# A change to a kernel

A Trainium2 kernel in raw Bass. Each change is traced through the code before it is run; then its result is given, and at the end why.

## The inputs

From the reference program:

~~~python
kernel_name = 'mk_gnn_resnorm_d4_gnn_r32_f0b73e'
~~~

The reference program's inputs, by name, type and shape:

~~~text
x: float32 [3125, 128]
src: int32 [100000]
dst: int32 [100000]
edge_attr_32: float32 [100000, 32]
edge_type_9: int32 [100000]
edge_weight: float32 [100000]
L0_gnn_W1: float32 [128, 128]
L0_gnn_b1: float32 [128]
L0_gnn_W2: float32 [128, 128]
L0_gnn_b2: float32 [128]
L1_gnn_Wq: float32 [128, 128]
L1_gnn_bq: float32 [128]
L1_gnn_Wk: float32 [128, 128]
L1_gnn_bk: float32 [128]
L1_gnn_Wv: float32 [128, 128]
L1_gnn_bv: float32 [128]
L1_gnn_We: float32 [32, 128]
L1_gnn_Wskip: float32 [128, 128]
L1_gnn_bskip: float32 [128]
L1_gnn_W1: float32 [128, 128]
L1_gnn_b1: float32 [128]
L1_gnn_W2: float32 [128, 128]
L1_gnn_b2: float32 [128]
L3_gnn_weights: float32 [3, 18, 128, 128]
L3_gnn_biases: float32 [3, 18, 128]
~~~

## The kernel

This version passes the check below. Parts that the changes do not touch are left out, as marked.

~~~python
from contextlib import ExitStack
import numpy as np
import concourse.bass as bass
from concourse import mybir
ALU = mybir.AluOpType
ACT = mybir.ActivationFunctionType
F32 = mybir.dt.float32
I32 = mybir.dt.int32
AX = mybir.AxisListType
P = 128
D = 128
N = 3125
E = 100000
BLOCKS = -(-N // P)
ROWS = BLOCKS * P
TILES = -(-E // P)
EDGES = TILES * P
PAD_NODE = ROWS - 1
CHUNK = 5
CHUNKS = BLOCKS // CHUNK
CW = CHUNK * D
PAIRS = TILES + BLOCKS - 1
GROUP = 8
ROUNDS = -(-PAIRS // (2 * GROUP))
PAIRS_PAD = ROUNDS * 2 * GROUP
PAIR_BLOCKS = -(-PAIRS_PAD // P)
PAIR_COLS = PAIR_BLOCKS * P
HEADS = 4
HEAD = D // HEADS
EDGE_DIM = 32
AW = D + HEADS
RELATIONS = 9
RW = 2 * RELATIONS * D
REC = 4
# ... lines 35 to 38 left out
BANK = 512
assert BLOCKS % CHUNK == 0 and TILES % (2 * SCAT) == 0
class Memory:
    spent = []
    def __init__(self, nc, stack):
        self.nc, self.stack = nc, stack
    @classmethod
    def clear(cls, nc):
        nc.clear_and_free_semaphores(cls.spent)
        nc.all_engine_barrier()
        cls.spent = []
    def sb(self, name, shape, dt=F32):
        return self.stack.enter_context(self.nc.sbuf_tensor(name, shape, dt))
    def sem(self, name):
        s = self.nc.alloc_semaphore(name)
        Memory.spent.append(s)
        return s
class Chain:
    def __init__(self, eng, sem, start=0):
        self.eng, self.sem, self.start, self.n = eng, sem, start, 0
# ... lines 59 to 72 left out
        filled, loaded, placed = m.sem("filled"), m.sem("loaded"), m.sem("placed")
        consts, packed, counted, summed, flagged, stored = (m.sem(n) for n in (
            "consts", "packed", "counted", "fall_sum", "flagged", "rec_stored"))
# ... lines 76 to 80 left out
        block = stack.enter_context(nc.Block())
# ... lines 82 to 117 left out
        def _(act):
            act.dma_start(dram["attr"][0:E, :].rearrange("(a n) d -> a (n d)", a=16),
                          edge_attr.rearrange("(a n) d -> a (n d)", a=16)).then_inc(moved, 16)
            act.wait_ge(filled, 7)
            act.dma_start(dram["attr"][E:EDGES, :], S["zero"][0:EDGES - E, 0:EDGE_DIM]).then_inc(moved, 16)
            act.wait_ge(moved, 32)
# ... lines 124 to 139 left out
            link(dve.tensor_copy(flag_f[:, :], S["ps"][0:1, 0:1]))
            dve.tensor_copy(S["flag"][:, :], flag_f[:, :]).then_inc(flagged, 1)
        @block.tensor
        def _(pe):
            pe.wait_ge(counted, 1)
            pe.wait_ge(placed, 4)
            pe.matmul(S["ps"][:, 0:1], S["ones"][:, :], nfall[:, :], start=True, stop=True).then_inc(summed, 1)
# ... lines 147 to 162 left out
        block = stack.enter_context(nc.Block())
# ... lines 164 to 180 left out
                step(dve.tensor_tensor(first[:, :], S["ps"][:, 0:1], total[:, :], ALU.add))
                step(dve.tensor_tensor(total[:, :], S["ps"][:, 1:2], total[:, :], ALU.add))
# ... lines 183 to 190 left out
        def _(pe):
            with pe.Fori(0, keys) as i:
                pe.wait_ge(ranked, i + 1)
                last = rank[:, TILES - 1:TILES]
                pe.matmul(S["ps"][:, 0:1], S["strict"][:, :], last, start=True, stop=True)
                pe.matmul(S["ps"][:, 1:2], S["ones"][:, :], last, start=True, stop=True).then_inc(prefixed, 1)
def scatter_records(nc, S, name, target, attr_from=None, attr_to=None):
# ... lines 198 to 202 left out
        copied = [m.sem(f"{name}_copied{h}") for h in range(2)]
# ... lines 204 to 207 left out
        block = stack.enter_context(nc.Block())
# ... lines 209 to 239 left out
            def _(act):
                act.dma_start(attr_from.rearrange("(a n) d -> a (n d)", a=P), attr_to.rearrange("(a n) d -> a (n d)", a=P)).then_inc(aside, 16)
            @block.sync
            def _(sp):
                sp.wait_ge(aside, 16)
                whole = attr_from.rearrange("(p c) d -> p c d", p=P)
                def one_round(i, again):
                    for h in range(2):
                        if again:
                            sp.wait_ge(sent[h], i * per)
                        sp.dma_start(feats[:, h * SCAT * EDGE_DIM:(h + 1) * SCAT * EDGE_DIM].rearrange("p (c d) -> p c d", d=EDGE_DIM),
                                     whole[:, bass.ds(i * (2 * SCAT) + h * SCAT, SCAT), :]).then_inc(fetched[h], 16)
                one_round(0, False)
                with sp.Fori(1, SCAT_ROUNDS) as i:
                    one_round(i, True)
def staircase(nc, S, dram, name, records, node_field, outputs, rows_out=False):
    with ExitStack() as stack:
        m = Memory(nc, stack)
        rows = m.sb(name + "_rows", [P, PAIR_BLOCKS, P * REC])
# ... lines 259 to 273 left out
        ready, counted, summed, tiled, got, stepped = (m.sem(name + n) for n in (
            "_iota", "_counted", "_sum", "_tiled", "_got", "_stepped"))
        order, built, turned, stored = (m.sem(name + n) for n in ("_order", "_built", "_turned", "_stored"))
        fields = rows[:, :, :].rearrange("p b (e r) -> p b e r", r=REC)
        block = stack.enter_context(nc.Block())
        n_rows = 2 if rows_out else 0
        @block.gpsimd
        def _(pool):
            pool.iota(pair[:, :], pattern=[[P, PAIR_BLOCKS]], base=0, channel_multiplier=1,
                      allow_small_or_imprecise_dtypes=True).then_inc(ready, 1)
            pool.iota(bnum[:, :], pattern=[[1, BLOCKS - 1]], base=1, channel_multiplier=0,
                      allow_small_or_imprecise_dtypes=True).then_inc(ready, 1)
            pool.wait_ge(tiled, 1)
            whole = records.rearrange("(t e) r -> t (e r)", e=P)
            for c in range(PAIR_BLOCKS):
                pool.indirect_dma_start(out=rows[:, c, :], out_offset=None, in_=whole,
                                        in_offset=bass.IndirectOffsetOnAxis(ap=tile_i[:, c:c + 1], axis=0)).then_inc(got, 16)
# ... lines 291 to 306 left out
        def _(dve):
# ... lines 308 to 314 left out
            link(dve.tensor_copy(count_i[:, :], S["ps"][:, 0:BLOCKS - 1]))
# ... lines 316 to 339 left out
            for n, (array, what) in enumerate([(S[name + "_loc"], None)] + outputs):
                if what is not None:
                    field, mult, add, cap = what
# ... lines 343 to 353 left out
                link(dve.tensor_copy(array[:, :], S["ps"][:, 0:PAIR_COLS]))
        @block.tensor
        def _(pe):
            pe.wait_ge(counted, 1)
            pe.matmul(S["ps"][:, 0:BLOCKS - 1], S["ones"][:, :], count[:, :], start=True, stop=True).then_inc(summed, 1)
            for n in range(1 + len(outputs)):
                pe.wait_ge(built, n_rows + n + 1)
                for c in range(PAIR_BLOCKS):
                    last = pe.transpose(S["ps"][:, c * P:(c + 1) * P], wide[:, c, :], S["ident"][:, :])
                last.then_inc(turned, 1)
# ... lines 364 to 366 left out
    _, values = nc.values_load_multi_w_load_instructions(
        S[name + "_steps"][0:1, bass.ds(start + base, GROUP)], engines=[eng], min_val=0, max_val=limits[table],
        skip_runtime_bounds_check_because="counts of blocks and tiles, capped when they were made")
    return values
def gather_sum(nc, S, tag, name, table, index, weight=None, degree=False, fresh=True):
    width = AW if degree else D
    with ExitStack() as stack:
        m = Memory(nc, stack)
        got = m.sb(tag + "_got", [P, 2, GROUP, AW])
        hot = m.sb(tag + "_hot", [P, 2, GROUP, P])
        cur = m.sb(tag + "_cur", [P, 2 * GROUP], I32)
        landed, copied, summed, added, heated = ([m.sem(f"{tag}_{n}{h}") for h in range(2)] for n in (
            "landed", "copied", "summed", "added", "hot"))
        acc_order, hot_order, cleared = m.sem(tag + "_acc"), m.sem(tag + "_hot"), m.sem(tag + "_cleared")
        sums, loc = S["sums"], S[name + "_loc"]
        block = stack.enter_context(nc.Block())
        @block.gpsimd
        def _(pool):
            with pool.Fori(0, ROUNDS) as i:
                for h in range(2):
                    pool.wait_ge(summed[h], i + 1)
                    pool.nop(nofuse=True)
                    pool.tensor_copy(cur[:, h * GROUP:(h + 1) * GROUP],
                                     index[:, bass.ds(i * (2 * GROUP) + h * GROUP, GROUP)]).then_inc(copied[h], 1)
                    pool.wait_ge(copied[h], i + 1)
                    pool.nop(nofuse=True)
                    for j in range(GROUP):
                        c = h * GROUP + j
                        pool.indirect_dma_start(out=got[:, h, j, 0:D], out_offset=None, in_=table,
                                                in_offset=bass.IndirectOffsetOnAxis(ap=cur[:, c:c + 1], axis=0)).then_inc(landed[h], 16)
# ... lines 397 to 412 left out
                    one = dve.tensor_tensor(hot[:, h], S["col"][:, :].unsqueeze(1).to_broadcast([P, GROUP, P]),
                                            loc[:, bass.ds(start, GROUP)].unsqueeze(2).to_broadcast([P, GROUP, P]), ALU.is_equal)
# ... lines 415 to 429 left out
        def _(pe):
# ... lines 431 to 434 left out
            with pe.Fori(0, ROUNDS) as i:
                for h in range(2):
# ... lines 437 to 439 left out
                    for j, part in enumerate(pairs_of(S["ps"], h, width)):
                        last = pe.matmul(part, hot[:, h, j, :], got[:, h, j, 0:width], start=True, stop=True)
                    last.then_inc(summed[h], 1)
def layer_norm(dve, link, S, rooted, root_of, t, out_of):
    for b in range(CHUNK):
        last = dve.bn_stats(S["stats"][:, b, :], t[:, b * D:(b + 1) * D])
    link(last)
    dve.nop(nofuse=True)
    for b in range(CHUNK):
        last = dve.bn_aggr(S["moments"][:, b, :], S["stats"][:, b, :])
# ... lines 450 to 453 left out
    for b in range(CHUNK):
        last = dve.tensor_scalar(out_of(b), t[:, b * D:(b + 1) * D], S["moments"][:, b, 0:1],
# ... lines 456 to 459 left out
def load_weights(nc, S, dram, w):
    with ExitStack() as stack:
        m = Memory(nc, stack)
        raw = m.sb("raw_w12", [P, 2, D])
        blank, raw_in, in_place, turned, kept = m.sem("w_blank"), m.sem("raw_in"), m.sem("w_in_place"), m.sem("w_turned"), m.sem("w_kept")
        block = stack.enter_context(nc.Block())
# ... lines 466 to 489 left out
        def _(pe):
            pe.wait_ge(raw_in, 32)
            for k in range(2):
                last = pe.transpose(S["ps"][:, k * D:(k + 1) * D], raw[:, k, :], S["ident"][:, :])
            last.then_inc(turned, 1)
        @block.vector
        def _(dve):
            dve.memset(S["w_e"][:, :], 0.0).then_inc(blank, 1)
            dve.wait_ge(turned, 1)
            dve.tensor_copy(S["w_l0"][:, :], S["ps"][:, 0:2 * D]).then_inc(kept, 1)
            dve.wait_ge(kept, 1)
def mlp_layer(nc, S, dram, tag, first):
    with ExitStack() as stack:
# ... lines 503 to 513 left out
        averaged, turned, kept, hidden, active, product, biased, gelued, rooted, order, normed, saved = (
            m.sem(f"{tag}_{n}") for n in ("averaged", "turned", "kept", "hidden", "active", "product", "biased",
                                          "gelued", "rooted", "order", "normed", "saved"))
        ps, half = S["ps"], CW // 2
# ... lines 518 to 523 left out
        block = stack.enter_context(nc.Block())
        @block.vector
        def _(dve):
            with dve.Fori(0, CHUNKS) as i:
                link = Chain(dve, order, i * STEPS)
                sums = chunk_of(S["sums"], i, AW).rearrange("p (b w) -> p b w", w=AW)
# ... lines 530 to 543 left out
                add = dve.tensor_tensor(t[:, :].rearrange("p (b d) -> p b d", d=D),
# ... lines 545 to 554 left out
                last = layer_norm(dve, link, S, rooted, i + 1, t,
# ... lines 556 to 560 left out
        def _(pe):
            with pe.Fori(0, CHUNKS) as i:
                pe.wait_ge(averaged, i + 1)
                for b in range(CHUNK):
                    last = pe.transpose(ps[:, b * D:(b + 1) * D], agg[:, b * D:(b + 1) * D], S["ident"][:, :])
                last.then_inc(turned, 1)
                pe.wait_ge(kept, i + 1)
                for a in range(2):
                    last = pe.matmul(up[:, a, :], w1, agg_t[:, a * half:(a + 1) * half], start=True, stop=True)
                last.then_inc(hidden, 1)
                pe.wait_ge(active, i + 1)
                for b in range(CHUNK):
                    last = pe.matmul(ps[:, 4 * BANK + b * D:4 * BANK + (b + 1) * D], hid_t[:, b * D:(b + 1) * D], w2,
                                     start=True, stop=True)
                last.then_inc(product, 1)
        @block.scalar
        def _(act):
            with act.Fori(0, CHUNKS) as i:
                act.wait_ge(turned, i + 1)
                act.activation(agg_t[:, :], ps[:, 0:CW], ACT.Copy).then_inc(kept, 1)
                act.wait_ge(hidden, i + 1)
                act.activation(hid_t[:, :].rearrange("p (a n) -> p a n", a=2), up,
                               ACT.Relu if first else ACT.Gelu_apprx_tanh, bias=b1).then_inc(active, 1)
                if not first:
                    act.wait_ge(biased, i + 1)
                    act.activation(t2[:, :], t[:, :], ACT.Gelu_apprx_tanh).then_inc(gelued, 1)
                act.wait_ge(S["var_ready"], i + 1)
                act.activation(S["root"][:, :], S["var"][:, :], ACT.Sqrt).then_inc(rooted, 1)
        if not first:
            @block.sync
            def _(sp):
                with sp.Fori(0, CHUNKS) as i:
                    sp.wait_ge(normed, i + 1)
                    sp.dma_start(dram["x2"][bass.ds(i * (CHUNK * P), CHUNK * P), :].rearrange("(b p) d -> p b d", p=P),
                                 chunk_of(S["x"], i).rearrange("p (b d) -> p b d", d=D)).then_inc(saved, 16)
                sp.wait_ge(saved, 16 * CHUNKS)
def project(nc, S, dram):
    with ExitStack() as stack:
        m = Memory(nc, stack)
        xs, x_t = m.sb("qkv_xs", [P, CW]), m.sb("qkv_xT", [P, CW])
        kv = m.sb("qkv_kv", [P, CHUNK, 2 * D])
        staged, turned, kept, product, split, saved = (m.sem("qkv_" + n) for n in (
            "staged", "turned", "kept", "product", "split", "saved"))
        ps = S["ps"]
        outs = ps[:, 2 * BANK:(2 + CHUNK) * BANK].rearrange("p (b n) -> p b n", b=CHUNK)
        block = stack.enter_context(nc.Block())
        @block.scalar
        def _(act):
            with act.Fori(0, CHUNKS) as i:
                act.wait_ge(split, i * 3 + 1)
                act.nop(nofuse=True)
                act.activation(xs[:, :], chunk_of(S["x"], i), ACT.Copy).then_inc(staged, 1)
                act.wait_ge(turned, i + 1)
                act.activation(x_t[:, :], ps[:, 0:CW], ACT.Copy).then_inc(kept, 1)
        @block.tensor
        def _(pe):
            with pe.Fori(0, CHUNKS) as i:
                pe.wait_ge(staged, i + 1)
                for b in range(CHUNK):
                    last = pe.transpose(ps[:, b * D:(b + 1) * D], xs[:, b * D:(b + 1) * D], S["ident"][:, :])
                last.then_inc(turned, 1)
                pe.wait_ge(kept, i + 1)
                for b in range(CHUNK):
                    last = pe.matmul(outs[:, b, :], x_t[:, b * D:(b + 1) * D], S["w_qkvs"][:, :], start=True, stop=True)
                last.then_inc(product, 1)
        @block.vector
        def _(dve):
            dve.sem_inc(split, 1)
            dve.sem_inc(saved, 16)
            with dve.Fori(0, CHUNKS) as i:
                dve.wait_ge(product, i + 1)
                for dest, lo, hi in ((chunk_of(S["q"], i).rearrange("p (b d) -> p b d", d=D), 0, D), (kv[:, :, :], D, 3 * D),
                                     (chunk_of(S["skip"], i).rearrange("p (b d) -> p b d", d=D), 3 * D, 4 * D)):
                    if hi - lo > D:
                        dve.wait_ge(saved, (i + 1) * 16)
                    dve.tensor_tensor(dest, outs[:, :, lo:hi],
                                      S["b_row"][:, lo:hi].unsqueeze(1).to_broadcast([P, CHUNK, hi - lo]), ALU.add).then_inc(split, 1)
        @block.sync
        def _(sp):
            with sp.Fori(0, CHUNKS) as i:
                sp.wait_ge(split, i * 3 + 4)
                sp.dma_start(dram["kv"][bass.ds(i * (CHUNK * P), CHUNK * P), :].rearrange("(b p) d -> p b d", p=P),
# ... lines 643 to 764 stand in the diff
    with ExitStack() as stack:
        m = Memory(nc, stack)
        turn = m.sb("mx_turn", [P, HR, P])
        node = m.sb("mx_node", [P, L])
        node_b = m.sb("mx_before", [P, L])
        node_a = m.sb("mx_after", [P, L])
        loc = m.sb("mx_loc", [P, L])
        bad = m.sb("mx_bad", [P, L])
        score = m.sb("mx_score", [P, HEADS, L])
        top = m.sb("mx_top", [P, HEADS, L])
        both = m.sb("mx_both", [P, L])
        ends = m.sb("mx_ends", [P, 2 * HEADS])
        anyc = m.sb("mx_any", [P, 1])
        over = m.sb("mx_over", [HEADS, 2, P])
        cross = m.sb("mx_cross", [HEADS, P + 1])
        into = m.sb("mx_into", [P, HEADS])
        front = m.sb("mx_front", [1, 1])
        turned, kept, stored, loaded, order, asked, told, ready, exped, done = (m.sem("mx_" + n) for n in (
            "turned", "kept", "stored", "loaded", "order", "asked", "told", "ready", "exped", "done"))
        fronted = m.sem("mx_fronted")
        ps = S["ps"]
        HALF_T = 14
        block = stack.enter_context(nc.Block())
        flat_alpha = dram["alpha"].rearrange("h b e -> h (b e)")
        flat_loc = dram["loc"].rearrange("b e -> (b e)")
        @block.tensor
        def _(pe):
            for n in range(HR):
                h, c = divmod(n, PAIR_BLOCKS)
                if n >= 4:
                    pe.wait_ge(kept, n - 3)
                pe.transpose(ps[:, (n % 4) * BANK:(n % 4) * BANK + P], S["alpha"][:, h, c * P:(c + 1) * P], S["ident"][:, :]).then_inc(turned, 1)
            for way in range(2):
                pe.wait_ge(asked, 2 * way + 1)
                pe.transpose(ps[0:HEADS, 4 * BANK:4 * BANK + P], ends[:, 0:HEADS], S["ident"][:, :])
                pe.transpose(ps[0:HEADS, 4 * BANK + P:4 * BANK + 2 * P], ends[:, HEADS:2 * HEADS], S["ident"][:, :]).then_inc(told, 1)
                pe.wait_ge(asked, 2 * way + 2)
                src = cross[:, 0:P] if way == 0 else cross[:, 1:P + 1]
                pe.transpose(ps[:, 5 * BANK:5 * BANK + HEADS], src, S["ident"][0:HEADS, 0:HEADS]).then_inc(told, 1)
            for n in range(HR):
                h, c = divmod(n, PAIR_BLOCKS)
                if n == 0:
                    pe.wait_ge(loaded, 16 * (4 + HEADS + HR))
                if n >= 4:
                    pe.wait_ge(done, n - 3)
                pe.transpose(ps[:, (n % 4) * BANK:(n % 4) * BANK + P], turn[:, n, :], S["ident"][:, :]).then_inc(turned, 1)
        @block.scalar
        def _(act):
            for n in range(HR):
                act.wait_ge(turned, n + 1)
                act.activation(turn[:, n, :], ps[:, (n % 4) * BANK:(n % 4) * BANK + P], ACT.Copy,
                               scale=float(HEAD) ** -0.5).then_inc(kept, 1)
            for h in range(HEADS):
                act.wait_ge(ready, h + 1)
                act.activation(score[:, h, :], score[:, h, :], ACT.Exp).then_inc(exped, 1)
            for n in range(HR):
                h, c = divmod(n, PAIR_BLOCKS)
                act.wait_ge(turned, HR + n + 1)
                act.activation(S["alpha"][:, h, c * P:(c + 1) * P], ps[:, (n % 4) * BANK:(n % 4) * BANK + P], ACT.Copy).then_inc(done, 1)
            act.wait_ge(done, HR)
        @block.sync
        def _(sp):
            sp.wait_ge(fronted, 1)
            sp.dma_start(dram["node"][0:1].rearrange("(a n) -> a n", a=1), front[:, :]).then_inc(stored, 16)
            for h in range(HEADS):
                sp.wait_ge(kept, (h + 1) * PAIR_BLOCKS)
                sp.dma_start(dram["alpha"][h].rearrange("(c p) e -> p c e", p=P),
                             turn[:, h * PAIR_BLOCKS:(h + 1) * PAIR_BLOCKS, :]).then_inc(stored, 16)
            sp.wait_ge(stored, 16 * (1 + HEADS))
# ... lines 834 to 836 left out
            for h in range(HEADS):
                sp.dma_start(score[:, h, :], flat_alpha[h, 0:P * L].rearrange("(p c) -> p c", p=P)).then_inc(loaded, 16)
            for h in range(HEADS):
                sp.wait_ge(exped, h + 1)
                sp.dma_start(flat_alpha[h, 0:P * L].rearrange("(p c) -> p c", p=P), score[:, h, :]).then_inc(stored, 16)
            sp.wait_ge(stored, 16 * (1 + 2 * HEADS))
            for h in range(HEADS):
                for c in range(PAIR_BLOCKS):
                    sp.dma_start(turn[:, h * PAIR_BLOCKS + c, :], dram["alpha"][h, c * P:(c + 1) * P, :]).then_inc(loaded, 16)
        @block.vector
        def _(dve):
            link = Chain(dve, order)
            dve.memset(front[:, :], -1.0).then_inc(fronted, 1)
            dve.wait_ge(loaded, 16 * (4 + HEADS))
            link(dve.tensor_scalar(bad[:, :], loc[:, :], 0.0, None, ALU.is_lt))
            link(dve.tensor_scalar(loc[:, :], loc[:, :], float(P), None, ALU.is_ge))
            link(dve.tensor_tensor(bad[:, :], bad[:, :], loc[:, :], ALU.add))
            for h in range(HEADS):
                link(dve.scalar_tensor_tensor(score[:, h, :], bad[:, :], -BIG, score[:, h, :], ALU.mult, ALU.add))
            link(dve.tensor_tensor(node_b[:, :], node_b[:, :], node[:, :], ALU.not_equal))
            link(dve.tensor_tensor(node_a[:, :], node_a[:, :], node[:, :], ALU.not_equal))
            for way, edge in enumerate((node_b, node_a)):
                link(dve.tensor_reduce(anyc[:, :], edge[:, :], AX.X, ALU.max))
                link(dve.tensor_scalar_mul(edge[:, :], edge[:, :], -BIG))
                link(dve.tensor_scalar_mul(ends[:, HEADS:2 * HEADS], anyc[:, :].to_broadcast([P, HEADS]), -BIG))
                src = score if way == 0 else top
                def run(a):
                    return a if way == 0 else a[:, ::-1]
                edge_last = L - 1 if way == 0 else 0
                for h in range(HEADS):
                    link(dve.tensor_tensor_scan(run(both[:, :]), run(edge[:, :]), run(src[:, h, :]), -BIG, ALU.add, ALU.max))
                    link(dve.tensor_copy(ends[:, h:h + 1], both[:, edge_last:edge_last + 1]))
                dve.engine_nop().then_inc(asked, 1)
                dve.wait_ge(told, 2 * way + 1)
                link(dve.tensor_copy(over[:, :, :], ps[0:HEADS, 4 * BANK:4 * BANK + 2 * P].rearrange("p (a n) -> p a n", a=2)))
                if way == 0:
                    link(dve.memset(cross[:, 0:1], -BIG))
                    link(dve.tensor_tensor_scan(cross[:, 1:P + 1], over[:, 1, :], over[:, 0, :], -BIG, ALU.add, ALU.max))
                else:
                    link(dve.memset(cross[:, P:P + 1], -BIG))
                    link(dve.tensor_tensor_scan(cross[:, 0:P][:, ::-1], over[:, 1, ::-1], over[:, 0, ::-1], -BIG, ALU.add, ALU.max))
                dve.engine_nop().then_inc(asked, 1)
                dve.wait_ge(told, 2 * way + 2)
                link(dve.tensor_copy(into[:, :], ps[:, 5 * BANK:5 * BANK + HEADS]))
                for h in range(HEADS):
                    dest = top[:, h, :] if way == 0 else both[:, :]
                    link(dve.tensor_tensor_scan(run(dest), run(edge[:, :]), run(src[:, h, :]), into[:, h:h + 1], ALU.add, ALU.max))
                    if way == 1:
                        link(dve.tensor_tensor(score[:, h, :], score[:, h, :], both[:, :], ALU.subtract))
                        dve.engine_nop().then_inc(ready, 1)
def weigh_values(nc, S, dram):
    with ExitStack() as stack:
        m = Memory(nc, stack)
# ... lines 890 to 944 stand in the diff
def residual_norm(nc, S, dram, tag, light, out=None):
    with ExitStack() as stack:
        m = Memory(nc, stack)
        t = m.sb(tag + "_t", [P, CW])
        S["stats"] = m.sb(tag + "_stats", [P, CHUNK, 6])
        S["moments"] = m.sb(tag + "_moments", [P, CHUNK, 2])
        S["var"], S["root"], S["rstd"] = (m.sb(tag + n, [P, CHUNK]) for n in ("_var", "_root", "_rstd"))
        S["var_ready"] = m.sem(tag + "_varready")
        rooted, order, normed, saved = (m.sem(f"{tag}_{n}") for n in ("rooted", "order", "normed", "saved"))
        STEPS = 5 if light else 4
        block = stack.enter_context(nc.Block())
        @block.vector
        def _(dve):
            tv = t[:, :].rearrange("p (b d) -> p b d", d=D)
            with dve.Fori(0, CHUNKS) as i:
                link = Chain(dve, order, i * STEPS)
                sums = chunk_of(S["sums"], i, AW).rearrange("p (b w) -> p b w", w=AW)[:, :, 0:D]
                x = chunk_of(S["x"], i).rearrange("p (b d) -> p b d", d=D)
                if light:
                    link(dve.scalar_tensor_tensor(tv, sums, 3.0, x, ALU.mult, ALU.add))
                    link(dve.scalar_tensor_tensor(tv, tv, 0.25, x, ALU.mult, ALU.add))
                else:
                    link(dve.tensor_tensor(tv, sums, x, ALU.add))
                last = layer_norm(dve, link, S, rooted, i + 1, t,
                                  lambda b: S["x"][:, bass.ds(i * CW + b * D, D)])
                last.then_inc(normed, 1)
                dve.wait_ge(normed, i + 1)
                assert link.n == STEPS, link.n
        @block.scalar
        def _(act):
            with act.Fori(0, CHUNKS) as i:
                act.wait_ge(S["var_ready"], i + 1)
                act.activation(S["root"][:, :], S["var"][:, :], ACT.Sqrt).then_inc(rooted, 1)
        if out is not None:
            @block.sync
            def _(sp):
                sp.wait_ge(normed, CHUNKS)
                whole = (BLOCKS - 1) * P
                sp.dma_start(out[0:whole, :].rearrange("(b p) d -> p b d", p=P),
                             S["x"][:, 0:(BLOCKS - 1) * D].rearrange("p (b d) -> p b d", d=D)).then_inc(saved, 16)
                sp.dma_start(out[whole:N, :], S["x"][0:N - whole, (BLOCKS - 1) * D:]).then_inc(saved, 16)
                sp.wait_ge(saved, 32)
def messages(nc, S, dram, weights, biases):
    PIECES = -(-RW // BANK)
    BUFS = PIECES
    with ExitStack() as stack:
# ... lines 991 to 995 left out
        loaded, staged, turned, kept, product, biased = (m.sem("ms_" + n) for n in (
            "loaded", "staged", "turned", "kept", "product", "biased"))
        saved = [m.sem(f"ms_saved{k}") for k in range(2)]
        ps = S["ps"]
        last_layer = weights.shape[0] - 1
        block = stack.enter_context(nc.Block())
        @block.sync
        def _(sp):
            sp.dma_start(w[:, :].rearrange("p (r h) -> p r h", h=D), weights[last_layer].rearrange("r e h -> e r h")).then_inc(loaded, 16)
            sp.dma_start(bias[:, :], biases[last_layer].rearrange("(a r) h -> a (r h)", a=1).to_broadcast([P, RW])).then_inc(loaded, 16)
            for k in range(2):
                sp.sem_inc(saved[k], 16)
            with sp.Fori(0, BLOCKS // CHUNK) as i:
                for b in range(CHUNK):
                    sp.wait_ge(biased, i * (CHUNK * PIECES) + (b + 1) * PIECES + BUFS)
                    sp.dma_start(dram["y"][bass.ds(i * (CHUNK * P) + b * P, P), :], y[:, 0, :] if b % 2 == 0 else y[:, 1, :]).then_inc(saved[b % 2], 16)
            sp.wait_ge(saved[0], 16 * (1 + 3 * CHUNKS))
            sp.wait_ge(saved[1], 16 * (1 + 2 * CHUNKS))
        @block.scalar
        def _(act):
            with act.Fori(0, CHUNKS) as i:
                act.wait_ge(product, i * (CHUNK * PIECES) + 1)
                act.nop(nofuse=True)
                act.activation(xs[:, :], chunk_of(S["x"], i), ACT.Copy).then_inc(staged, 1)
                act.wait_ge(turned, i + 1)
                act.activation(x_t[:, :], ps[:, 0:CW], ACT.Copy).then_inc(kept, 1)
        @block.tensor
        def _(pe):
            pe.wait_ge(loaded, 32)
            pe.sem_inc(product, 1)
            with pe.Fori(0, CHUNKS) as i:
                pe.wait_ge(staged, i + 1)
                for b in range(CHUNK):
                    last = pe.transpose(ps[:, b * D:(b + 1) * D], xs[:, b * D:(b + 1) * D], S["ident"][:, :])
                last.then_inc(turned, 1)
                pe.wait_ge(kept, i + 1)
                for b in range(CHUNK):
                    for k in range(PIECES):
                        n = b * PIECES + k
                        cols = min(BANK, RW - k * BANK)
# ... lines 1036 to 1040 left out
        def _(dve):
            dve.sem_inc(biased, BUFS)
            dve.wait_ge(loaded, 32)
            with dve.Fori(0, CHUNKS) as i:
                for b in range(CHUNK):
                    before = i * 3 + b // 2 if b % 2 == 0 else i * 2 + b // 2
                    dve.wait_ge(saved[b % 2], (before + 1) * 16)
                    for k in range(PIECES):
                        n = b * PIECES + k
                        cols = min(BANK, RW - k * BANK)
# ... lines 1051 to 1054 left out
def gnn_kernel(nc, ins, out):
    def scratch(name, shape, dt=F32):
        return nc.dram_tensor(name, shape, dt, kind="Internal").ap()
    dram = {
        "rec_by_dst": scratch("rec_by_dst", [EDGES, REC]), "rec_by_src": scratch("rec_by_src", [EDGES, REC]),
        "attr": scratch("attr", [EDGES, EDGE_DIM]), "attr_given": scratch("attr_given", [EDGES, EDGE_DIM]), "flag": scratch("flag", [1, 1], I32),
        "steps": scratch("steps", [3, PAIR_COLS], I32), "loc": scratch("loc", [PAIR_COLS, P]),
        "node": scratch("node", [PAIR_COLS * P + P]), "kv": scratch("kv", [ROWS, 2 * D]),
        "ve": scratch("ve", [PAIRS_PAD, P, D]), "alpha": scratch("alpha", [HEADS, PAIR_COLS, P]),
        "x2": scratch("x2", [ROWS, D]), "y": scratch("y", [ROWS, RW]),
    }
    Memory.spent = []
    with ExitStack() as stack:
        m = Memory(nc, stack)
        S = {
            "ident": m.sb("ident", [P, P]), "strict": m.sb("strict", [P, P]), "ones": m.sb("ones", [P, P]),
            "col": m.sb("col", [P, P]), "part": m.sb("part", [P, 1]), "flag": m.sb("flag_i", [1, 1], I32),
# ... lines 1072 to 1074 left out
            "dst_loc": m.sb("dst_loc", [P, PAIR_COLS]), "d_src": m.sb("d_src", [P, PAIR_COLS], I32),
# ... lines 1076 to 1078 left out
            "w_e": m.sb("w_e", [P, 4 * D]), "b_col": m.sb("b_col", [P, 2]), "b_row": m.sb("b_row", [P, 6 * D]),
            "ps": stack.enter_context(nc.psum_tensor("ps", [P, 8 * BANK], F32)),
# ... lines 1081 to 1107 left out
            S["alpha"] = a.sb("alpha_cols", [P, HEADS, PAIR_COLS])
# ... lines 1109 to 1141 left out
~~~

## The check

Each version is built for the chip and then run in the instruction-level simulator with its race detector on. The run must end, and the outputs must be finite and agree with the reference within bounds. A version can fail by a data race, a semaphore race, a deadlock, NaN or inf, wrong values, a read of memory that it has not written, or a refusal by the build. The simulator fills memory that was never written with NaN and refuses most reads of bytes that still belong to an earlier tile. The race detector takes semaphore waits and drains, with what follows from them, as order. Queue order serves between TensorE's matmuls and transposes, except in the row-tile case below; on another engine it does not order a compute instruction's write after an earlier compute instruction's read, whatever the distance. It also counts as data races, when nothing orders them, two engines on one PSUM bank and 32-partition quadrant, reads included; two matmuls from different row tiles of one tiling mode into one bank and quadrant; and two Pool instructions in which different Q7 cores both read or both write the same 16 partitions, the cores being counted from each operand's start partition. A wait on an engine's compute instruction covers its earlier compute instructions. Most reads of SBUF or PSUM bytes last written under another tensor's name are refused, padding included.

## Change 1, to the kernel above

~~~diff
--- before.py
+++ after.py
@@ -643,122 +643,133 @@
                              kv[:, :, :]).then_inc(saved, 16)
             sp.wait_ge(saved, 16 * (CHUNKS + 1))
 def scores(nc, S, dram):
-    HALF = GROUP // 2
-    WHOLE = PAIRS_PAD // (2 * HALF)
-    with ExitStack() as stack:
-        m = Memory(nc, stack)
-        kv = m.sb("sc_kv", [P, 2, HALF, 2 * D])
-        kve = m.sb("sc_kve", [P, 2, HALF, 2 * D])
-        attr = m.sb("sc_attr", [P, 2, HALF * EDGE_DIM])
+    STEP = P // EDGE_DIM
+    WAYS = 4
+    WHOLE = PAIRS_PAD // (WAYS * STEP)
+    with ExitStack() as stack:
+        m = Memory(nc, stack)
+        kv = m.sb("sc_kv", [P, WAYS, STEP, 2 * D])
+        kve = m.sb("sc_kve", [P, WAYS, STEP, 2 * D])
+        attr = m.sb("sc_attr", [P, WAYS, STEP * EDGE_DIM])
         attr_t = m.sb("sc_attrT", [P, 2, P])
-        locb = m.sb("sc_locb", [P, 2, HALF * P])
-        hot_t = m.sb("sc_hotT", [P, 2, HALF * P])
-        prod = m.sb("sc_prod", [P, 2, HALF * D])
-        cur = m.sb("sc_cur", [P, 2 * HALF], I32)
+        locb = m.sb("sc_locb", [P, WAYS, STEP * P])
+        hot_t = m.sb("sc_hotT", [P, WAYS, STEP * P])
+        prod = m.sb("sc_prod", [P, 2, STEP * D])
+        cur = m.sb("sc_cur", [P, WAYS * STEP], I32)
         landed, copied, featured, placed, turned, kept, heated, product, added, multiplied, scored, saved = (
-            [m.sem(f"sc_{n}{h}") for h in range(2)] for n in ("landed", "copied", "featured", "placed", "turned",
+            [m.sem(f"sc_{n}{h}") for h in range(WAYS)] for n in ("landed", "copied", "featured", "placed", "turned",
             "kept", "heated", "product", "added", "multiplied", "scored", "saved"))
         cleared = m.sem("sc_cleared")
         ps = S["ps"]
         block = stack.enter_context(nc.Block())
-        def qe(h):
-            return ps[:, h * 2 * BANK:h * 2 * BANK + HALF * D]
-        def feat(h):
-            return ps[:, h * 2 * BANK + BANK:h * 2 * BANK + BANK + HALF * D]
+        def qe(q):
+            return ps[:, (q % 2) * 2 * BANK:(q % 2) * 2 * BANK + STEP * D]
+        def feat(q):
+            return ps[:, (q % 2) * 2 * BANK + BANK:(q % 2) * 2 * BANK + BANK + STEP * D]
+        def turn(q):
+            return ps[:, (4 + q % 2) * BANK:(4 + q % 2) * BANK + P]
+        def before_last(eng, sems, q, i):
+            if q < 2:
+                eng.wait_ge(sems[q + 2], i + 1)
+            else:
+                eng.wait_ge(sems[q - 2], i + 2)
         @block.gpsimd
         def _(pool):
             with pool.Fori(0, WHOLE) as i:
-                for h in range(2):
-                    pool.wait_ge(added[h], i + 1)
+                for q in range(WAYS):
+                    pool.wait_ge(added[q], i + 1)
                     pool.nop(nofuse=True)
-                    pool.tensor_copy(cur[:, h * HALF:(h + 1) * HALF],
-                                     S["d_src"][:, bass.ds(i * (2 * HALF) + h * HALF, HALF)]).then_inc(copied[h], 1)
-                    pool.wait_ge(copied[h], i + 1)
+                    pool.tensor_copy(cur[:, q * STEP:(q + 1) * STEP],
+                                     S["d_src"][:, bass.ds(i * (WAYS * STEP) + q * STEP, STEP)]).then_inc(copied[q], 1)
+                    pool.wait_ge(copied[q], i + 1)
                     pool.nop(nofuse=True)
-                    for j in range(HALF):
-                        c = h * HALF + j
-                        pool.indirect_dma_start(out=kv[:, h, j, :], out_offset=None, in_=dram["kv"],
-                                                in_offset=bass.IndirectOffsetOnAxis(ap=cur[:, c:c + 1], axis=0)).then_inc(landed[h], 16)
+                    for j in range(STEP):
+                        c = q * STEP + j
+                        pool.indirect_dma_start(out=kv[:, q, j, :], out_offset=None, in_=dram["kv"],
+                                                in_offset=bass.IndirectOffsetOnAxis(ap=cur[:, c:c + 1], axis=0)).then_inc(landed[q], 16)
         @block.sync
         def _(sp):
             with sp.Fori(0, WHOLE) as i:
-                for h in range(2):
-                    start = i * (2 * HALF) + h * HALF
-                    sp.wait_ge(turned[h], i + 1)
+                for q in range(WAYS):
+                    start = i * (WAYS * STEP) + q * STEP
                     _, rows = nc.values_load_multi_w_load_instructions(
-                        S["dst_steps"][0:1, bass.ds(start + 2 * PAIR_COLS, HALF)], engines=[mybir.EngineType.SP], min_val=0,
+                        S["dst_steps"][0:1, bass.ds(start + 2 * PAIR_COLS, STEP)], engines=[mybir.EngineType.SP], min_val=0,
                         max_val=(TILES - 1) * P, skip_runtime_bounds_check_because="tile numbers capped when they were made")
-                    for j in range(HALF):
-                        sp.dma_start(attr[:, h, j * EDGE_DIM:(j + 1) * EDGE_DIM],
-                                     dram["attr"][bass.ds(rows[j], P), :]).then_inc(featured[h], 16)
-                    sp.wait_ge(heated[h], i + 1)
-                    sp.dma_start(locb[:, h, :], dram["loc"][bass.ds(start, HALF), :].rearrange("(a k) e -> a (k e)", a=1)
-                                 .to_broadcast([P, HALF * P])).then_inc(placed[h], 16)
+                    sp.wait_ge(turned[q], i + 1)
+                    for j in range(STEP):
+                        sp.dma_start(attr[:, q, j * EDGE_DIM:(j + 1) * EDGE_DIM],
+                                     dram["attr"][bass.ds(rows[j], P), :]).then_inc(featured[q], 16)
+                    sp.wait_ge(heated[q], i + 1)
+                    sp.dma_start(locb[:, q, :], dram["loc"][bass.ds(start, STEP), :].rearrange("(a k) e -> a (k e)", a=1)
+                                 .to_broadcast([P, STEP * P])).then_inc(placed[q], 16)
         @block.scalar
         def _(act):
-            for h in range(2):
-                act.sem_inc(kept[h], 1)
-                act.sem_inc(saved[h], 16)
+            for q in range(WAYS):
+                act.sem_inc(saved[q], 16)
             with act.Fori(0, WHOLE) as i:
-                for h in range(2):
-                    act.wait_ge(turned[h], i + 2)
-                    act.wait_ge(product[h], i + 1)
-                    act.activation(attr_t[:, h, :], ps[:, (4 + h) * BANK:(4 + h) * BANK + P], ACT.Copy).then_inc(kept[h], 1)
-                for h in range(2):
-                    act.wait_ge(added[h], i + 2)
-                    act.dma_start(dram["ve"][bass.ds(i * (2 * HALF) + h * HALF, HALF), :, :].rearrange("k e d -> e k d"),
-                                  kve[:, h, :, D:2 * D]).then_inc(saved[h], 16)
-            for h in range(2):
-                act.wait_ge(saved[h], 16 * (WHOLE + 1))
+                for q in range(WAYS):
+                    act.wait_ge(turned[q], i + 2)
+                    before_last(act, product, q, i)
+                    act.activation(attr_t[:, q % 2, :], turn(q), ACT.Copy).then_inc(kept[q], 1)
+                    act.wait_ge(added[q], i + 2)
+                    act.dma_start(dram["ve"][bass.ds(i * (WAYS * STEP) + q * STEP, STEP), :, :].rearrange("k e d -> e k d"),
+                                  kve[:, q, :, D:2 * D]).then_inc(saved[q], 16)
+            for q in range(WAYS):
+                act.wait_ge(saved[q], 16 * (WHOLE + 1))
         @block.vector
         def _(dve):
             dve.memset(S["alpha"][:, :, :], 0.0).then_inc(cleared, 1)
             dve.wait_ge(cleared, 1)
-            for h in range(2):
-                for s in (heated, added, scored):
-                    dve.sem_inc(s[h], 1)
+            for q in range(WAYS):
+                for s in (heated, added, scored, kept):
+                    dve.sem_inc(s[q], 1)
+            def heat(i, q):
+                dve.wait_ge(placed[q], (i + 1) * 16)
+                dve.wait_ge(product[q], i + 1)
+                dve.tensor_scalar(hot_t[:, q, :], locb[:, q, :], S["part"][:, 0:1], None, ALU.is_equal).then_inc(heated[q], 1)
+            def score(i, q):
+                dve.wait_ge(landed[q], (i + 1) * (16 * STEP))
+                dve.wait_ge(product[q], i + 2)
+                dve.wait_ge(saved[q], (i + 1) * 16)
+                dve.tensor_tensor(kve[:, q].rearrange("p k (a d) -> p k a d", a=2), kv[:, q].rearrange("p k (a d) -> p k a d", a=2),
+                                  feat(q).rearrange("p (k d) -> p k d", d=D).unsqueeze(2).to_broadcast([P, STEP, 2, D]),
+                                  ALU.add).then_inc(added[q], 1)
+                dve.wait_ge(added[q], i + 2)
+                dve.tensor_tensor(prod[:, q % 2, :].rearrange("p (k d) -> p k d", d=D), qe(q).rearrange("p (k d) -> p k d", d=D),
+                                  kve[:, q, :, 0:D], ALU.mult).then_inc(multiplied[q], 1)
+                dve.wait_ge(multiplied[q], i + 1)
+                dve.tensor_reduce(S["alpha"][:, :, bass.ds(i * (WAYS * STEP) + q * STEP, STEP)].rearrange("p a k -> p k a"),
+                                  prod[:, q % 2, :].rearrange("p (k a c) -> p k a c", a=HEADS, c=HEAD), AX.X, ALU.add).then_inc(scored[q], 1)
             with dve.Fori(0, WHOLE) as i:
-                for h in range(2):
-                    dve.wait_ge(placed[h], (i + 1) * 16)
-                    dve.wait_ge(product[h], i + 1)
-                    dve.tensor_scalar(hot_t[:, h, :], locb[:, h, :], S["part"][:, 0:1], None, ALU.is_equal).then_inc(heated[h], 1)
-                for h in range(2):
-                    dve.wait_ge(landed[h], (i + 1) * (16 * HALF))
-                    dve.wait_ge(product[h], i + 2)
-                    dve.wait_ge(saved[h], (i + 1) * 16)
-                    dve.tensor_tensor(kve[:, h].rearrange("p k (a d) -> p k a d", a=2), kv[:, h].rearrange("p k (a d) -> p k a d", a=2),
-                                      feat(h).rearrange("p (k d) -> p k d", d=D).unsqueeze(2).to_broadcast([P, HALF, 2, D]),
-                                      ALU.add).then_inc(added[h], 1)
-                    dve.wait_ge(added[h], i + 2)
-                    dve.tensor_tensor(prod[:, h, :].rearrange("p (k d) -> p k d", d=D), qe(h).rearrange("p (k d) -> p k d", d=D),
-                                      kve[:, h, :, 0:D], ALU.mult).then_inc(multiplied[h], 1)
-                    dve.wait_ge(multiplied[h], i + 1)
-                    dve.tensor_reduce(S["alpha"][:, :, bass.ds(i * (2 * HALF) + h * HALF, HALF)].rearrange("p a k -> p k a"),
-                                      prod[:, h, :].rearrange("p (k a c) -> p k a c", a=HEADS, c=HEAD), AX.X, ALU.add).then_inc(scored[h], 1)
-                    dve.wait_ge(scored[h], i + 2)
+                heat(i, 0)
+                heat(i, 1)
+                for q in range(WAYS):
+                    if q + 2 < WAYS:
+                        heat(i, q + 2)
+                    score(i, q)
+            for q in range(WAYS):
+                dve.wait_ge(scored[q], WHOLE + 1)
         @block.tensor
         def _(pe):
-            for h in range(2):
-                pe.sem_inc(turned[h], 1)
-                pe.sem_inc(product[h], 1)
+            for q in range(WAYS):
+                pe.sem_inc(turned[q], 1)
+                pe.sem_inc(product[q], 1)
             with pe.Fori(0, WHOLE) as i:
-                for h in range(2):
-                    pe.wait_ge(featured[h], (i + 1) * (16 * HALF))
-                    pe.wait_ge(kept[h], i + 1)
-                    pe.transpose(ps[:, (4 + h) * BANK:(4 + h) * BANK + P], attr[:, h, :], S["ident"][:, :]).then_inc(turned[h], 1)
-                for h in range(2):
-                    start = i * (2 * HALF) + h * HALF
+                for q in range(WAYS):
+                    start = i * (WAYS * STEP) + q * STEP
                     _, cols = nc.values_load_multi_w_load_instructions(
-                        S["dst_steps"][0:1, bass.ds(start + PAIR_COLS, HALF)], engines=[mybir.EngineType.PE], min_val=0,
+                        S["dst_steps"][0:1, bass.ds(start + PAIR_COLS, STEP)], engines=[mybir.EngineType.PE], min_val=0,
                         max_val=(BLOCKS - 1) * D, skip_runtime_bounds_check_because="block numbers are counts of blocks")
-                    pe.wait_ge(kept[h], i + 2)
-                    pe.wait_ge(scored[h], i + 1)
-                    pe.wait_ge(heated[h], i + 2)
-                    pe.matmul(feat(h), attr_t[:, h, :], S["w_e"][:, :], start=True, stop=True)
-                    for j in range(HALF):
-                        last = pe.matmul(qe(h)[:, j * D:(j + 1) * D], hot_t[:, h, j * P:(j + 1) * P],
-                                         S["q"][:, bass.ds(cols[j], D)], start=True, stop=True)
-                    last.then_inc(product[h], 1)
+                    pe.wait_ge(featured[q], (i + 1) * (16 * STEP))
+                    before_last(pe, kept, q, i)
+                    pe.transpose(turn(q), attr[:, q, :], S["ident"][:, :]).then_inc(turned[q], 1)
+                    before_last(pe, scored, q, i)
+                    pe.wait_ge(heated[q], i + 2)
+                    for j in range(STEP):
+                        pe.matmul(qe(q)[:, j * D:(j + 1) * D], hot_t[:, q, j * P:(j + 1) * P],
+                                  S["q"][:, bass.ds(cols[j], D)], start=True, stop=True)
+                    pe.wait_ge(kept[q], i + 2)
+                    pe.matmul(feat(q), attr_t[:, q % 2, :], S["w_e"][:, :], start=True, stop=True).then_inc(product[q], 1)
 def softmax_maxima(nc, S, dram):
     L = PAIRS_PAD
     HR = HEADS * PAIR_BLOCKS
@@ -890,55 +901,77 @@
         ve = m.sb("wv_ve", [P, 2, GROUP, D])
         pv = m.sb("wv_pv", [P, 2, GROUP, AW])
         hot = m.sb("wv_hot", [P, 2, GROUP, P])
-        landed, weighed, summed, added = ([m.sem(f"wv_{n}{h}") for h in range(2)] for n in ("landed", "weighed", "summed", "added"))
-        acc_order, cleared = m.sem("wv_acc"), m.sem("wv_cleared")
-        sums = S["sums"]
+        landed, weighed, summed, added, heated, copied, acc_order = ([m.sem(f"wv_{n}{h}") for h in range(2)] for n in (
+            "landed", "weighed", "summed", "added", "hot", "copied", "acc"))
+        cleared = m.sem("wv_cleared")
+        sums = [S["sums"], m.sb("wv_odd", [P, BLOCKS * AW])]
         block = stack.enter_context(nc.Block())
         @block.sync
         def _(sp):
             with sp.Fori(0, ROUNDS) as i:
                 for h in range(2):
-                    sp.wait_ge(weighed[h], i * 3 + 1)
+                    sp.wait_ge(weighed[h], i + 1)
                     sp.dma_start(ve[:, h], dram["ve"][bass.ds(i * (2 * GROUP) + h * GROUP, GROUP), :, :]
                                  .rearrange("k e d -> e k d")).then_inc(landed[h], 16)
+        @block.gpsimd
+        def _(pool):
+            with pool.Fori(0, ROUNDS) as i:
+                for h in range(2):
+                    pool.wait_ge(summed[h], i + 1)
+                    pool.nop(nofuse=True)
+                    pool.wait_ge(landed[h], (i + 1) * 16)
+                    pool.nop(nofuse=True)
+                    pool.tensor_tensor(pv[:, h, :, 0:D].rearrange("p k (a c) -> p k a c", c=HEAD),
+                                       ve[:, h].rearrange("p k (a c) -> p k a c", c=HEAD),
+                                       S["alpha"][:, :, bass.ds(i * (2 * GROUP) + h * GROUP, GROUP)].rearrange("p a k -> p k a")
+                                       .unsqueeze(3).to_broadcast([P, GROUP, HEADS, HEAD]), ALU.mult).then_inc(weighed[h], 1)
+        @block.scalar
+        def _(act):
+            with act.Fori(0, ROUNDS) as i:
+                for h in range(2):
+                    act.wait_ge(summed[h], i + 1)
+                    act.nop(nofuse=True)
+                    act.activation(pv[:, h, :, D:AW], S["alpha"][:, :, bass.ds(i * (2 * GROUP) + h * GROUP, GROUP)]
+                                   .rearrange("p a k -> p k a"), ACT.Copy).then_inc(copied[h], 1)
         @block.vector
         def _(dve):
-            dve.memset(sums[:, :], 0.0).then_inc(cleared, 1)
-            dve.wait_ge(cleared, 1)
-            dve.sem_inc(acc_order, 1)
-            for h in range(2):
-                dve.sem_inc(added[h], 1)
-                dve.sem_inc(weighed[h], 1)
+            dve.memset(sums[0][:, :], 0.0).then_inc(cleared, 1)
+            dve.memset(sums[1][:, :], 0.0).then_inc(cleared, 1)
+            dve.wait_ge(cleared, 2)
+            for k in range(2):
+                dve.sem_inc(acc_order[k], 1)
+                dve.sem_inc(added[k], 1)
+                dve.sem_inc(weighed[k], 1)
             with dve.Fori(0, ROUNDS) as i:
                 columns = []
                 for h in range(2):
                     start = i * (2 * GROUP) + h * GROUP
                     columns.append(load_columns(nc, S, mybir.EngineType.DVE, "dst", 0, start))
-                    probs = S["alpha"][:, :, bass.ds(start, GROUP)].rearrange("p a k -> p k a")
                     dve.wait_ge(summed[h], i + 1)
                     dve.tensor_tensor(hot[:, h], S["col"][:, :].unsqueeze(1).to_broadcast([P, GROUP, P]),
                                       S["dst_loc"][:, bass.ds(start, GROUP)].unsqueeze(2).to_broadcast([P, GROUP, P]),
-                                      ALU.is_equal).then_inc(weighed[h], 1)
-                    dve.tensor_copy(pv[:, h, :, D:AW], probs).then_inc(weighed[h], 1)
-                    dve.wait_ge(landed[h], (i + 1) * 16)
-                    dve.tensor_tensor(pv[:, h, :, 0:D].rearrange("p k (a c) -> p k a c", c=HEAD),
-                                      ve[:, h].rearrange("p k (a c) -> p k a c", c=HEAD),
-                                      probs.unsqueeze(3).to_broadcast([P, GROUP, HEADS, HEAD]), ALU.mult).then_inc(weighed[h], 1)
+                                      ALU.is_equal).then_inc(heated[h], 1)
                 for h in range(2):
                     dve.wait_ge(summed[h], i + 2)
                     for j, (part, col) in enumerate(zip(pairs_of(S["ps"], h, AW), columns[h])):
-                        dve.wait_ge(acc_order, i * (2 * GROUP) + h * GROUP + j + 1)
-                        dve.tensor_tensor(sums[:, bass.ds(col, AW)], sums[:, bass.ds(col, AW)], part, ALU.add).then_inc(acc_order, 1)
-                    dve.wait_ge(acc_order, i * (2 * GROUP) + h * GROUP + GROUP + 1)
+                        k, n = j % 2, j // 2
+                        dve.wait_ge(acc_order[k], i * GROUP + h * (GROUP // 2) + n + 1)
+                        dve.tensor_tensor(sums[k][:, bass.ds(col, AW)], sums[k][:, bass.ds(col, AW)], part, ALU.add).then_inc(acc_order[k], 1)
+                    for k in range(2):
+                        dve.wait_ge(acc_order[k], i * GROUP + (h + 1) * (GROUP // 2) + 1)
                     dve.sem_inc(added[h], 1)
+            dve.tensor_tensor(sums[0][:, :], sums[0][:, :], sums[1][:, :], ALU.add).then_inc(cleared, 1)
+            dve.wait_ge(cleared, 3)
         @block.tensor
         def _(pe):
             for h in range(2):
                 pe.sem_inc(summed[h], 1)
             with pe.Fori(0, ROUNDS) as i:
                 for h in range(2):
-                    pe.wait_ge(weighed[h], i * 3 + 4)
+                    pe.wait_ge(heated[h], i + 1)
+                    pe.wait_ge(copied[h], i + 1)
                     pe.wait_ge(added[h], i + 1)
+                    pe.wait_ge(weighed[h], i + 2)
                     for j, part in enumerate(pairs_of(S["ps"], h, AW)):
                         last = pe.matmul(part, hot[:, h, j, :], pv[:, h, j, :], start=True, stop=True)
                     last.then_inc(summed[h], 1)
~~~

### Trace

1. Hunks in diff order.
- `scores` sizes: `STEP`=4, `WAYS`=4. `kv`, `kve`, `attr`, `locb`, `hot_t` and `cur` get four slots; `attr_t` and `prod` keep two. There are twelve semaphore families of four.
- PSUM: `qe` uses bank 0 or 2, `feat` bank 1 or 3, `turn` bank 4 or 5, all by `q % 2`. The new `before_last` waits on the slot two earlier.
- Pool and SP: four-way loops, with the SP register load moved ahead of the wait.
- ACT: activation and store are merged per `q`, and the `kept` start moves to DVE.
- DVE: `heat`/`score` are interleaved, and the wait on `scored` leaves the loop.
- PE: transpose and matmuls are merged per `q`, with `feat` last.
- `weigh_values`: Pool multiplies, ACT copies the probabilities, DVE keeps `hot` and accumulates in two buffers `sums[0]`, `sums[1]`, with a final add.

2. Counts. `TILES`=782 and `BLOCKS`=25, so `PAIRS`=806, `ROUNDS`=51 and `PAIRS_PAD`=816. `WHOLE` = 816/16 = 51 exactly. The last slice starts at 50*16+12 = 812 and ends at 816. `attr[:, q, :]` is 4*32=128 columns, which fits the 128x128 transpose. `qe` and `feat` are 512 fp32 each, one bank.

3. Space. `scores` now holds 16+16 KiB (`kv`, `kve`), 2 (`attr`), 1 (`attr_t`), 8+8 (`locb`, `hot_t`) and 4 (`prod`), about 55 KiB. The printed tensors of `softmax_maxima` take 14 (`turn`), six of 3.2, and two of 12.75, plus small ones: about 60 KiB. That phase follows with `alpha` alive too and builds; the tensors of `scores` itself take less, but `S["q"]` is alive beside them, so the larger `scores` only likely fits. `weigh_values` takes about 8+8.25+8+12.9, near 37 KiB. Semaphores: `scores` uses 49 and `weigh_values` 15, against the 256 on the core, of which some are reserved; where `Memory.clear` is called is left out.

4. Does a `kept` start from DVE race with ACT's increments? PE's first wait is `kept[2] >= 1`. ACT raises `kept[2]` only after `turned[2] >= 2`, which PE makes after that wait, so only DVE's increment can meet it. Likewise `kept[3] >= 1` at q=1. `kept[0] >= 2` needs both the start and ACT's first. In a middle trip i=20, `kept[0] >= 22` needs all 22. Each threshold consumes every increment that exists so far.

5. PSUM banks 4 and 5. At q=2 PE waits `kept[0] >= i+2`, so ACT has read bank 4. At q=0 it waits `kept[2] >= i+1`, the previous trip's read. Trip 50, q=3: `kept[1] >= 52`, equal to 1+51.

6. Banks 0 to 3. The wait `before_last(pe, scored, q, i)` precedes the `qe` matmuls and, in program order, `feat`. At q=2 it is `scored[0] >= i+2`, reached when `score(i, 0)` reduces; that increment covers the two earlier DVE PSUM reads. At q=0 it is `scored[2] >= i+1`. DVE reads after `product[q] >= i+2`, which sits on `feat`, after the four `qe` matmuls; matmuls complete in program order. Slots q and q+1 use disjoint banks, so no engine pair meets in one.

7. `attr_t[:, q % 2]` is rewritten by ACT after `product[q-2] >= i+2`, or `product[q+2] >= i+1`. The last reader, `feat`, carries that very increment.

8. The removed per-slot `scored` wait protected `prod`. Can `score(i, 2)` overwrite `prod[:, 0]` while the reduce of `score(i, 0)` reads it? DVE queue order does not serve. Before the multiply comes `dve.wait_ge(product[q], i + 2)`; PE raised `product[2]` only after waiting `scored[0] >= i+2`. For q=0 the same chain runs through `scored[2] >= i+1`. The order holds transitively. `kve` is rewritten after `saved[q]`, and its DVE reader was waited on by `multiplied[q]`.

9. Other slots. `hot_t[q]` is written after `product[q] >= i+1`. `locb[q]` is refilled after `heated[q] >= i+1`, `attr[q]` after `turned[q] >= i+1`, `kv[q]` and `cur[q]` after `added[q] >= i+1`, which itself followed the full `landed[q]` count of 64(i+1). No sharing of a DMA semaphore lets a partial count pass, since every wait asks for the whole sum.

10. Progress, trip 0. SP fills all four slots. DVE does heats 0, 1, 2. PE transposes q=0, multiplies, waits `kept[0] >= 2`; ACT gives it since `product[2]` starts at 1. `product[0]`=2, so `score(0,0)` gives `added[0]`=2. ACT stores and turns to q=1; PE's `kept[1]` follows, then `product[1]` and score 1. PE at q=2 needs `scored[0]`=2, present. For q=3, heat 3 came before score 1, and `kept[3]` needs `added[2]`, which needs only `product[2]`. In trip 1 `heat(1,0)` needs `product[0] >= 2` and the refill behind `heated[0] >= 2`, both met. Nothing circular. The final `saved` of 16*52 and `scored` of 52 are reached.

11. Register loads: 16 values per body on SP and PE. DVE holds 16 per body in `weigh_values` already, through two `load_columns` calls. The `dst_steps` bytes are not written here, so moving the load ahead of the wait is harmless.

12. `weigh_values`, Pool. Operands `pv`, `ve` and `alpha` are all SBUF, fp32, with shape [128, 8, 4, 32]; Pool touches no PSUM. All start at partition 0, so each core keeps its own partitions. The write to `pv` follows `summed[h] >= i+1`, the read of `ve` follows `landed[h] >= 16(i+1)`. ACT writes columns 128 to 131 of `pv`, disjoint bytes, after the same `summed`. PE waits for `copied`, `heated` and `weighed`, so all 132 columns and `hot` are written.

13. `weighed` has a DVE start and Pool increments. SP waits `weighed[h] >= 1` first; Pool's first increment needs the DMA issued after it. Then SP needs 2 and PE needs 2, each being both increments. At i=50 PE needs 52 = 1+51.

14. Accumulation. Each `acc_order[k]` starts at 1 and gains 4 per half, 8 per trip. For i=0, h=1, n=0 the wait is 5, after four increments. In trip 50, h=1, n=3: 400+4+3+1=408, and the closing wait is 409 = 1+408. In-place adds to one buffer are thus serial, also where columns coincide; the other buffer is separate. `added[h]` rises after both chains' closing waits, so PE cannot write banks still being read.

15. The `wv_odd` buffer is cleared whole before `cleared >= 2`. The final add reads both after the last `acc_order` waits and needs equal shapes: `sums[1]` is 25*132, and the allocation of `S["sums"]` is left out. Its readers use `chunk_of(S["sums"], i, AW)` over 5 chunks of 5 blocks, which agrees with 3300 columns. The sum of two partial sums equals the old total up to rounding. `cleared >= 3` closes it.

16. Weighing. No fault was met. The riskiest new access is the rewrite of the shared `prod` half without its direct `scored` wait; `dve.wait_ge(product[q], i + 2)` behind PE's `before_last(pe, scored, q, i)` closes it. Remaining doubt lies in the unseen width of `S["sums"]` and the unseen semaphore clearing. The forecast is a pass.

Verdict before the run: it passes the check (chance of passing: 88 in 100).

### Result

The version passed the check.

## Why change 1 passed

A near version was refused by the build:

~~~text
AssertionError: tensor_tensor on nc.gpsimd: is_equal with in0 dt.float32, in1 dt.float32 and out dt.float32 has no Pool-engine datapath: with a floating-point out the Pool engine runs only pow, or add, subtract and mult on floating-point inputs (neuron-cc: NCC_IBIR766 "the Pool engine only supports pow/add/subtract/mult for float TensorTensor", or NCC_IXCG966 / NCC_IXCG083 when in0 is a 32- or 64-bit integer); use nc.vector.tensor_tensor
  line 1171, in kernel: gnn_kernel(nc, aps, out)
  line 1146, in gnn_kernel: weigh_values(nc, S, dram)
  line 916, in weigh_values: @block.gpsimd
  line 922, in _: pool.tensor_tensor(hot[:, h], S["col"][:, :].unsqueeze(1).to_broadcast([P, GROUP, P]),
~~~

From that version to this one:

~~~diff
--- before.py
+++ after.py
@@ -920,7 +920,10 @@
                     pool.wait_ge(summed[h], i + 1)
                     pool.nop(nofuse=True)
-                    pool.tensor_tensor(hot[:, h], S["col"][:, :].unsqueeze(1).to_broadcast([P, GROUP, P]),
-                                       S["dst_loc"][:, bass.ds(i * (2 * GROUP) + h * GROUP, GROUP)].unsqueeze(2)
-                                       .to_broadcast([P, GROUP, P]), ALU.is_equal).then_inc(heated[h], 1)
+                    pool.wait_ge(landed[h], (i + 1) * 16)
+                    pool.nop(nofuse=True)
+                    pool.tensor_tensor(pv[:, h, :, 0:D].rearrange("p k (a c) -> p k a c", c=HEAD),
+                                       ve[:, h].rearrange("p k (a c) -> p k a c", c=HEAD),
+                                       S["alpha"][:, :, bass.ds(i * (2 * GROUP) + h * GROUP, GROUP)].rearrange("p a k -> p k a")
+                                       .unsqueeze(3).to_broadcast([P, GROUP, HEADS, HEAD]), ALU.mult).then_inc(weighed[h], 1)
         @block.scalar
         def _(act):
@@ -946,9 +949,7 @@
                     columns.append(load_columns(nc, S, mybir.EngineType.DVE, "dst", 0, start))
                     dve.wait_ge(summed[h], i + 1)
-                    dve.wait_ge(landed[h], (i + 1) * 16)
-                    dve.tensor_tensor(pv[:, h, :, 0:D].rearrange("p k (a c) -> p k a c", c=HEAD),
-                                      ve[:, h].rearrange("p k (a c) -> p k a c", c=HEAD),
-                                      S["alpha"][:, :, bass.ds(start, GROUP)].rearrange("p a k -> p k a")
-                                      .unsqueeze(3).to_broadcast([P, GROUP, HEADS, HEAD]), ALU.mult).then_inc(weighed[h], 1)
+                    dve.tensor_tensor(hot[:, h], S["col"][:, :].unsqueeze(1).to_broadcast([P, GROUP, P]),
+                                      S["dst_loc"][:, bass.ds(start, GROUP)].unsqueeze(2).to_broadcast([P, GROUP, P]),
+                                      ALU.is_equal).then_inc(heated[h], 1)
                 for h in range(2):
                     dve.wait_ge(summed[h], i + 2)
~~~

The place where the change could most easily have broken is the new Pool block in `weigh_values`, which must give Pool only arithmetic that it can run. Its one compute call is `pool.tensor_tensor(pv[:, h, :, 0:D]...` with `ALU.mult`, with `pv`, `ve` and `S["alpha"]` all F32 in SBUF. The near version had `ALU.is_equal` into `hot[:, h]` there. The build refused it: for `tensor_tensor` on `nc.gpsimd` with a floating-point out, Pool runs only pow, or add, subtract and mult on floating-point inputs. That rule comes from the message. This version exchanges the two jobs: the comparison goes to `dve.tensor_tensor(hot[:, h], ...)` and the product to Pool.

The exchange needs its waits. `pool.wait_ge(landed[h], (i + 1) * 16)` guards `ve`, and `pool.wait_ge(summed[h], i + 1)` guards the old `pv`. `sp.wait_ge(weighed[h], i + 1)` holds back the refill of `ve`. PE waits on `heated`, `copied`, and `weighed[h]` at `i + 2`, so all 132 columns and `hot` are ready.

In `scores`, `prod` keeps two slots while `q` now runs over four, and it is kept safe without the old `scored` wait: PE raises `product[q]` only after `before_last(pe, scored, q, i)`, and DVE waits `product[q]` at `i + 2` before it writes `prod` again. A chip run was not made.

The trace in hindsight. The forecast was right. Steps 6 and 8 decided `scores`; steps 12 to 14 decided `weigh_values`. Step 10 has one false clause: "`added[2]`, which needs only `product[2]`". `score` also waits `landed[2]` at 64 and `saved[2]` at 16 in trip 0; both are supplied, so the conclusion stands. Step 9 has one false count: the increment that meets `added[q] >= i+1` in trip i was made after `landed[q]` reached 64i, not 64(i+1), since the gathers of trip i are issued only behind that wait; 64i is the full count of all gathers issued so far, so the slots are still safe. The other numbers recount correctly, among them 51 trips, 49 and 15 semaphores, and 409 for `acc_order`. Step 12 checked memory, dtype and shape but not the ALU operation, which is what the near version failed on; `ALU.mult` is among the permitted ones. Step 11 closed the 16 register loads by comparison with DVE. The pass settles that, together with the left-out width of `S["sums"]` and the left-out semaphore clearing that steps 3, 15 and 16 leaned on.

To carry over. When elementwise work moves to the Pool engine, check the ALU operation against what Pool runs for a floating-point out, besides memory, dtype and waits. When more ways share the same slots and a direct wait goes, find the chain through another engine that replaces it.
